# A change to a kernel

A Trainium2 kernel in raw Bass. Each change is traced through the code before it is run; then its result is given, and at the end why.

## The inputs

From the reference program:

~~~python
kernel_name = 'mk_flamingo_gated_d1_seqx_r4_38d104'
~~~

The reference program's inputs, by name, type and shape:

~~~text
x: float32 [32, 128, 512]
ctx_2048: float32 [32, 128, 512]
mask_BxS2_bk0: bool [32, 128]
g_xattn: float32 [1]
g_ffn: float32 [1]
L0_ffn_w_gate: float32 [512, 2048]
L0_ffn_w_up: float32 [512, 2048]
L0_ffn_w_down: float32 [2048, 512]
~~~

## The kernel

This version passes the check below. Parts that the changes do not touch are left out, as marked.

~~~python
from contextlib import ExitStack
import concourse.bass as bass
from concourse import mybir
F32 = mybir.dt.float32
F32R = mybir.dt.float32r
BF16 = mybir.dt.bfloat16
U8 = mybir.dt.uint8
ALU = mybir.AluOpType
ACT = mybir.ActivationFunctionType
AX = mybir.AxisListType
P = 128
B, S, D = 32, 128, 512
M = 128
I = 2048
KC = D // P
GROUP = 4
QS = 4
IQ = I // QS
HALF = 512
TILES = HALF // P
PAIRS = B * S // (2 * HALF)
STEPS = PAIRS * QS
UNITS = 2 * STEPS
BUILT = 2 * QS
PROD = 7
# ... lines 26 to 28 left out
RING = 8
# ... lines 30 to 33 left out
X_TO = (0, 1, 5, 3, 4, 2, 6)
X_AT = {m: i for i, m in enumerate(X_TO)}
CONVERT = {1: (0,), 2: (1,), 3: (2, 3)}
# ... lines 37 to 47 stand in the diff
def flamingo_gated(nc, x, ctx, mask, g_xattn, g_ffn, w_gate, w_up, w_down, out):
    xnT_dram = nc.dram_tensor("xnT_scratch", [PAIRS, P, KC, 2 * HALF], F32).ap()
    x1_dram = nc.dram_tensor("x1_scratch", [B, S, D], F32).ap()
    w_dram = nc.dram_tensor("w_scratch", [BUILT, PROD, P, 8 * P], F32).ap()
    xm_dram = nc.dram_tensor("xm_scratch", [PAIRS - 1, PROD, P, 2, 2, HALF], F32).ap()
    dn_dram = nc.dram_tensor("dn_scratch", [QS, P, 2 * GROUP * D], F32).ap()
    gate_view = w_gate.rearrange("(c p) i -> p c i", p=P)
    up_view = w_up.rearrange("(c p) i -> p c i", p=P)
    raw_dram = nc.dram_tensor("down_scratch", [QS, P, GROUP * D], F32).ap()
    down_view = w_down.rearrange("(q p j) n -> q p (j n)", p=P, j=GROUP)
    out_view = out.rearrange("b s d -> s b d")
    x1_view = x1_dram.rearrange("b s d -> s b d")
    whole = ExitStack()
    with whole:
# ... lines 62 to 64 left out
        class Place:
            def __init__(self, at):
                self.at = at
            def __call__(self, name, shape, dtype, size):
# ... lines 69 to 71 left out
                t = nc.alloc_sbuf_tensor_at(name, shape, dtype, offset=base + self.at)
                self.at += (n + 31) // 32 * 32
                assert self.at <= ARENA, (name, self.at)
# ... lines 75 to 78 left out
        xm = sb("xm", [P, PROD, 2, 2, HALF], F32R, 4)
        w_ring = sb("w_ring", [P, PROD, 2, 2, 2, P], F32R, 4)
# ... lines 81 to 83 left out
        rows = sb("rows", [P, RING, D], F32, 4)
        ffn_gate = sb("ffn_gate", [P, 1], F32, 4)
        shared = sb.at
# ... lines 87 to 120 left out
        hidden = sb("hidden", [P, 2, GROUP, HALF], F32, 4)
        beats = sb("beats", [P, 6, HALF], BF16, 2)
        part = sb("part", [P, 2, HALF], BF16, 2)
        at_hi = sb.at
        h_hi = sb("h_hi", [P, 2, GROUP, HALF], F32R, 4)
        h_lo = sb("h_lo", [P, 2, GROUP, HALF], F32R, 4)
        dn = sb("dn", [P, 2, GROUP, D], F32R, 4)
        x_out = sb("x_out", [P, 2, HALF], F32R, 4)
        h_abs = Place(at_hi)("h_abs", [P, 2, GROUP, HALF], F32, 4)
# ... lines 130 to 152 left out
        x1_stored = [sem(f"x1_stored{k}") for k in range(4)]
# ... lines 154 to 157 left out
        w_loaded = [sem(f"w_loaded{k}") for k in range(PROD)]
# ... lines 159 to 161 left out
        down_copied, dn_raw_loaded, dn_stored, dn_loaded = (
            sem(n) for n in ("down_copied", "dn_raw_loaded", "dn_stored", "dn_loaded"))
        dn_hi_done, dn_lo_done = sem("dn_hi_done"), sem("dn_lo_done")
        made = [sem(f"made{k}") for k in range(PROD)]
        a0_copied, a1_copied, d0_copied = ([sem(f"{n}_copied{e}") for e in range(2)] for n in ("a0", "a1", "d0"))
        c11_done, c12_done, c22_done = ([sem(f"{n}_done{e}") for e in range(2)] for n in ("c11", "c12", "c22"))
        silu0_done, silu1_done = ([sem(f"{n}_done{e}") for e in range(2)] for n in ("silu0", "silu1"))
        h0_done, h1_done = ([sem(f"{n}_done{e}") for e in range(2)] for n in ("h0", "h1"))
        abs_done, beats_done, part_done, diff_done, wins_done, kept_done = (
            sem(n) for n in ("abs_done", "beats_done", "part_done", "diff_done", "wins_done", "kept_done"))
        h_hi_done, h_lo_done = sem("h_hi_done"), sem("h_lo_done")
        y_done, y_added, stored = sem("y_done"), sem("y_added"), sem("stored")
        rows_loaded = [sem(f"rows_loaded{h}") for h in range(2)]
        def x1_row(b):
            return rows[:, b] if b < RING else x1[:, b % 4]
        def load_w_piece(sp, u, blk):
            wait(sp, spread_done, 4 * u + blk)
            view = (gate_view, up_view)[blk // 2]
            q = u // 2
            sp.dma_start(w_raw[:], view[:, 2 * (blk % 2):2 * (blk % 2) + 2, q * IQ:(q + 1) * IQ]
                         ).then_inc(w_raw_loaded, 16)
        def load_x_blk(sp, p, k):
            wait(sp, x_lo_done, 7 * (2 * p + k))
# ... lines 185 to 189 left out
        def spread(act, u, blk):
            act.wait_ge(w_raw_loaded, 16 * (4 * u + blk + 1))
            wait(act, w_lo_done, 7 * u)
            g = u % 2
            nc.scalar.activation(w_blk[:, blk], w_raw[:].rearrange("p c (m j) -> p j c m", j=GROUP)[:, 2 * g:2 * g + 2],
                                 ACT.Copy).then_inc(spread_done, 1)
        def w_high(act, u, k):
            if k in (0, 1, 6):
                act.wait_ge(spread_done, 4 * u + (1, 2, 0, 0, 0, 0, 4)[k])
            else:
                act.wait_ge(sums_done, 4 * u + (0, 0, 3, 1, 2, 4)[k])
            if u > 0:
                act.wait_ge(made[k], 2 * u)
                act.wait_ge(w_stored[k], 16 * u)
            nc.scalar.activation(w_ring[:, k, :, 0], w_blk[:, W_FROM[k]], ACT.Copy).then_inc(w_hi_done, 1)
        def w_low(engine, instructions, u, k):
            engine.wait_ge(w_hi_done, 7 * u + k + 1)
            instructions.tensor_tensor(w_ring[:, k, :, 1], w_blk[:, W_FROM[k]], w_ring[:, k, :, 0].bitcast(F32),
                                       ALU.subtract).then_inc(w_lo_done, 1)
        def w_sum(dve, u, i):
            if i == 0:
                dve.wait_ge(spread_done, 4 * u + 4)
                nc.vector.tensor_tensor(w_blk[:, 4], w_blk[:, 2], w_blk[:, 3], ALU.add).then_inc(sums_done, 1)
            if i == 1:
                dve.wait_ge(sums_done, 4 * u + 1)
                nc.vector.tensor_tensor(w_blk[:, 2], w_blk[:, 0], w_blk[:, 2], ALU.subtract).then_inc(sums_done, 1)
            if i == 2:
                dve.wait_ge(w_lo_done, 7 * u + 1)
                dve.wait_ge(sums_done, 4 * u + 2)
                nc.vector.tensor_tensor(w_blk[:, 0], w_blk[:, 4], w_blk[:, 0], ALU.subtract).then_inc(sums_done, 1)
            if i == 3:
                dve.wait_ge(w_lo_done, 7 * u + 2)
                dve.wait_ge(sums_done, 4 * u + 3)
                nc.vector.tensor_tensor(w_blk[:, 1], w_blk[:, 1], w_blk[:, 0], ALU.subtract).then_inc(sums_done, 1)
# ... lines 224 to 227 left out
        def x_high(act, p, k, i):
# ... lines 229 to 233 left out
            if p > 0:
                wait(act, x_out_stored, 16 * (7 * (n - 2) + i))
            nc.scalar.activation(x_to(p, k, i)[0], x_blk[:, X_FROM[i]], ACT.Copy).then_inc(x_hi_done, 1)
        def x_low(engine, instructions, p, k, i):
            high, low = x_to(p, k, i)
            engine.wait_ge(x_hi_done, 7 * (2 * p + k) + i + 1)
            instructions.tensor_tensor(low, x_blk[:, X_FROM[i]], high.bitcast(F32), ALU.subtract).then_inc(x_lo_done, 1)
        def x_sum(dve, p, k, i):
            n = 2 * p + k
            if i == 3:
                dve.wait_ge(x_lo_done, 7 * n + 1)
                nc.vector.tensor_tensor(x_blk[:, 0], x_blk[:, 1], x_blk[:, 0], ALU.subtract).then_inc(x_sum_done, 1)
            if i == 4:
                dve.wait_ge(x_sum_done, 4 * n + 1)
                nc.vector.tensor_tensor(x_blk[:, 1], x_blk[:, 3], x_blk[:, 1], ALU.subtract).then_inc(x_sum_done, 1)
            if i == 5:
                dve.wait_ge(x_lo_done, 7 * n + 3)
                dve.wait_ge(x_sum_done, 4 * n + 2)
                nc.vector.tensor_tensor(x_blk[:, 3], x_blk[:, 3], x_blk[:, 0], ALU.subtract).then_inc(x_sum_done, 1)
            if i == 6:
# ... lines 254 to 260 stand in the diff
        block = whole.enter_context(nc.Block())
        @block.sync
        def _(sp):
            def load(b):
                wait(sp, av_done, b - RING + 1)
                wait(sp, x1_done, b - RING + 1)
# ... lines 267 to 274 left out
            def x_stored_at(s, point):
                if (at := x_point(s, point)) is not None:
                    store_x(*at)
            def store_w(u, k):
                sp.wait_ge(w_lo_done, 7 * u + k + 1)
                sp.dma_start(w_dram[u, k], w_ring[:, k].rearrange("p e h c m -> p (e h c m)").bitcast(F32)
# ... lines 281 to 289 stand in the diff
                if s < QS:
                    if s == 0:
                        sp.wait_ge(down_copied, 16)
                    else:
# ... lines 294 to 302 stand in the diff
                sp.dma_start(dn_dram[q], dn[:].rearrange("p h j n -> p (h j n)").bitcast(F32)).then_inc(dn_stored, 16)
            def load_xm(p, k):
                sp.wait_ge(made[k], 4 * QS * p)
                if k == 0:
                    sp.wait_ge(x_out_stored, 16 * 14 * p)
                sp.dma_start(xm[:, k].rearrange("p h c n -> p (h c n)").bitcast(F32),
                             xm_dram[p - 1, k].rearrange("p h c n -> p (h c n)")).then_inc(xm_loaded[k], 16)
            def rows_out(p, order):
                h = ORDER[order]
# ... lines 312 to 324 stand in the diff
                    sp.dma_start(mask_in, mask.rearrange("b m -> (b m)").rearrange("(a n) -> a n", a=1)
                                 .to_broadcast([P, B * M])).then_inc(mask_loaded, 16)
                    for n, g in enumerate((g_xattn, g_ffn)):
                        sp.dma_start(gates_in[:, n:n + 1], g.rearrange("(a n) -> a n", a=1)
                                     .to_broadcast([P, 1])).then_inc(gates_loaded, 16)
            load_w_piece(sp, 0, 0)
            for n in range(SLOTS):
                if 0 <= n - 5 < B:
                    if n + 3 < B:
                        load(n + 3)
                    if n - 5 >= RING:
                        sp.wait_ge(x1_done, n - 4)
                        sp.dma_start(x1_dram[n - 5], x1[:, (n - 5) % 4]).then_inc(x1_stored[(n - 5) % 4], 16)
                b = n - LAG
                if b >= 0 and b % TILES == TILES - 1:
                    h = b // TILES
# ... lines 341 to 405 stand in the diff
                    b = B - RING + TILES * h + t
                    sp.dma_start(out_view[:, b], rows[:, TILES * h + t]).then_inc(stored, 16)
            sp.wait_ge(stored, 16 * (2 * (PAIRS - 1) + RING))
        @block.gpsimd
        def _(pool):
# ... lines 411 to 429 left out
            for n in range(SLOTS):
# ... lines 431 to 450 left out
                if n in CONVERT:
                    pool.wait_ge(mask_loaded, 16)
                    for at_m in CONVERT[n]:
# ... lines 454 to 464 stand in the diff
                b = n - 1
                if 0 <= b < B:
                    wait(act, scores_done, b - 1)
# ... lines 468 to 472 left out
                if 0 <= b < B:
                    act.wait_ge(neg_max_done, b + 1)
                    wait(act, pT_done, b - 1)
# ... lines 476 to 478 left out
                if b < B:
                    wait(act, xT_done, b - 1)
# ... lines 481 to 485 left out
                if 0 <= b < B:
                    h = b // TILES
# ... lines 488 to 490 left out
                    if b % TILES == 0:
                        wait(act, xnT_stored[h % 2], 16 * (h // 2))
                    act.wait_ge(nT_done, b + 1)
                    nc.scalar.activation(x1nT[:, h % 2, :, (b % TILES) * P:(b % TILES) * P + P], ps_nT,
                                         ACT.Copy).then_inc(nT_copied, 1)
                b = n - 3
                if 0 <= b < B:
                    act.wait_ge(pT_done, b + 1)
                    wait(act, av_done, b - 1)
                    nc.scalar.activation(probsT[:, b % 2], ps_pT[:, 0:P], ACT.Copy).then_inc(pT_copied, 1)
                if n == 1:
# ... lines 502 to 513 stand in the diff
                act.wait_ge(made[0], 2 * u + e + 1)
                wait(act, h0_done[e], u)
                nc.scalar.activation(cp[:, e, 0], ps_a[e][:], ACT.Copy).then_inc(a0_copied[e], 1)
            def copy_a1(u, e):
                act.wait_ge(made[2], 2 * u + e + 1)
# ... lines 519 to 527 stand in the diff
                nc.scalar.activation(cp[:, e, 0], cp[:, e, 0], ACT.Silu).then_inc(silu0_done[e], 1)
            def silu1(u, e):
                act.wait_ge(c12_done[e], u + 1)
                nc.scalar.activation(cp[:, e, 1], cp[:, e, 1], ACT.Silu).then_inc(silu1_done[e], 1)
# ... lines 532 to 542 stand in the diff
                nc.scalar.activation(dn[:, 0, j], dn[:, 1, j].bitcast(F32), ACT.Copy).then_inc(dn_hi_done, 1)
            def x_high_at(s, point):
                if (at := x_point(s, point)) is not None:
                    x_high(act, *at)
# ... lines 547 to 549 left out
            for k in range(4):
                act.wait_ge(x1_stored[k], 16 * (B - RING) // 4)
# ... lines 552 to 559 stand in the diff
                if s > 0:
# ... lines 561 to 639 stand in the diff
            for n in range(SLOTS):
                if n < B:
# ... lines 642 to 657 left out
                if 0 <= b < B:
                    wait(dve, probs_done, b - 1)
# ... lines 660 to 668 left out
                if 0 <= b < B:
                    dve.wait_ge(out_scale_done, b + 1)
                    dve.wait_ge(av_done, b + 1)
                    if b >= RING + 4:
                        dve.wait_ge(x1_stored[b % 4], 16 * ((b - RING) // 4))
# ... lines 674 to 676 left out
                if 0 <= b < B:
                    wait(dve, nT_done, b - 1)
                    dve.wait_ge(rstd_done[1], b + 1)
                    nc.vector.tensor_scalar(x1n[:, b % 2], x1_row(b), bn_mv[:, 1, b % RING, 0:1],
                                            rstd[:, 1, b % RING:b % RING + 1], ALU.subtract, ALU.mult).then_inc(x1n_done, 1)
# ... lines 682 to 688 left out
                    nc.vector.tensor_scalar(gate_valid[:], valid[:], xattn_gate[:], None, ALU.mult).then_inc(gate_valid_done, 1)
                if n - 1 in W0_AT:
# ... lines 691 to 702 stand in the diff
                dve.wait_ge(made[1], 2 * u + e + 1)
# ... lines 704 to 710 stand in the diff
            def add_c12(u, e):
                dve.wait_ge(made[5], 2 * u + e + 1)
# ... lines 713 to 725 stand in the diff
            def compare(s, order, pairs):
                hs = 2 * s + order
                h = ORDER[order]
# ... lines 729 to 741 stand in the diff
                nc.vector.tensor_tensor(beats[:, 2:4], beats[:, 2:4], beats[:, 0:2], ALU.subtract).then_inc(diff_done, 1)
                nc.vector.tensor_tensor(part[:], part[:], beats[:, PAIR[0, 3]:PAIR[0, 3] + 1].to_broadcast([P, 2, HALF]),
                                        ALU.add)
                dve.wait_ge(diff_done, hs + 1)
# ... lines 746 to 756 stand in the diff
                                                   ALU.mult).then_inc(kept_done, 1)
# ... lines 758 to 764 stand in the diff
                n = TILES * (2 * s + order) + t
                h = ORDER[order]
                dve.wait_ge(y_done, n + 1)
                if s >= QS and s % QS == 0 and t == 0:
                    dve.wait_ge(rows_loaded[h], 16 * (s // QS))
                row = rows[:, TILES * h + t]
# ... lines 771 to 874 stand in the diff
            for t in range(TILES):
                add_y(s, 1, t)
        @block.tensor
        def _(pe):
            pe.wait_ge(ident_done, 1)
            for n in range(SLOTS):
                b = n - 1
                if 0 <= b < B:
                    pe.wait_ge(ctx_in_loaded[b % RING], 16 * (b // RING + 1))
                    wait(pe, cT_copied, b)
                    for c in range(KC):
                        last = nc.tensor.transpose(ps_cT[:, c], ctx_in[:, b % RING, c * P:(c + 1) * P], ident[:])
                    last.then_inc(cT_done, 1)
                    pe.wait_ge(xn_done, b + 1)
                    wait(pe, xT_copied, b)
                    for c in range(KC):
                        last = nc.tensor.transpose(ps_xT[:, c], xn[:, b % 2, c * P:(c + 1) * P], ident[:])
                    last.then_inc(xT_done, 1)
                b = n - 2
                if 0 <= b < B:
                    pe.wait_ge(xT_copied, b + 1)
                    pe.wait_ge(cT_copied, b + 1)
                    wait(pe, neg_scores_done, b - 1)
                    for c in range(KC):
                        last = nc.tensor.matmul(ps_sc[b % 2][:, 0:M], xnT[:, b % 2, c], ctxT[:, b % 2, c],
                                                start=(c == 0), stop=(c == KC - 1))
                    last.then_inc(scores_done, 1)
                b = n - 7
                if 0 <= b < B:
                    pe.wait_ge(x1n_done, b + 1)
                    wait(pe, nT_copied, b)
                    for c in range(KC):
                        last = nc.tensor.transpose(ps_nT[:, c], x1n[:, b % 2, c * P:(c + 1) * P], ident[:])
                    last.then_inc(nT_done, 1)
                b = n - 4
                if 0 <= b < B:
                    pe.wait_ge(pT_copied, b + 1)
                    wait(pe, x1_done, b - 1)
# ... lines 913 to 915 left out
                if 0 <= b < B:
                    pe.wait_ge(probs_done, b + 1)
                    wait(pe, pT_copied, b)
                    nc.tensor.transpose(ps_pT[:, 0:P], probs[:, b % 2], ident[:]).then_inc(pT_done, 1)
            bank = (ps_a, ps_c, ps_a, ps_d, ps_a, ps_d, ps_a)
            def product(u, k, e):
                p = u // (2 * QS)
# ... lines 923 to 930 stand in the diff
                        pe.wait_ge(xm_loaded[k], 16 * p)
                if k == 0:
                    wait(pe, h0_done[e], u)
                    if u == 0:
                        pe.wait_ge((xT_copied, cT_copied)[e], B)
                if k == 1:
                    wait(pe, c11_done[e], u)
# ... lines 938 to 941 left out
                if k == 3:
                    wait(pe, c12_done[e], u)
# ... lines 944 to 951 left out
                to = bank[k][e][:]
                begins = k in (0, 1, 3)
                for c in range(2):
                    nc.tensor.matmul(to, w_ring[:, k, e, 0, c], xm[:, k, 0, c], start=begins and c == 0, stop=False,
                                     skip_group_check=not begins)
                    nc.tensor.matmul(to, w_ring[:, k, e, 0, c], xm[:, k, 1, c], start=False, stop=False,
                                     skip_group_check=not begins)
                    last = nc.tensor.matmul(to, w_ring[:, k, e, 1, c], xm[:, k, 0, c], start=False, stop=c == 1,
                                            skip_group_check=not begins)
                last.then_inc(made[k], 1)
            def down(s, order):
                hs = 2 * s + order
# ... lines 964 to 971 stand in the diff
                    if n < 2:
# ... lines 973 to 984 stand in the diff
                    for e in range(2):
                        product(u, k, e)
                if u >= 2:
                    down(u // 2 - 1, u % 2)
            down(STEPS - 1, 0)
            down(STEPS - 1, 1)
# ... lines 991 to 1005 left out
~~~

## The check

Each version is built for the chip and then run in the instruction-level simulator with its race detector on. The run must end, and the outputs must be finite and agree with the reference within bounds. A version can fail by a data race, a semaphore race, a deadlock, NaN or inf, wrong values, a read of memory that it has not written, or a refusal by the build. The simulator fills memory that was never written with NaN and refuses most reads of bytes that still belong to an earlier tile.

## Change 1, to the kernel above

~~~diff
--- before.py
+++ after.py
@@ -37,11 +37,24 @@
 KEEP = {0: (2, ALU.is_ge, 2.0), 1: (0, ALU.is_ge, 1.0), 2: (1, ALU.is_le, 0.0), 3: (3, ALU.is_le, 1.0)}
 PAIR = {(0, 1): 0, (2, 3): 1, (1, 3): 2, (0, 2): 3, (1, 2): 4, (0, 3): 5}
 ORDER = (1, 0)
-SPREAD0 = {2: 0, 3: 1, 4: 2, 5: 3}
-W0_AT = {6: 0, 7: 1, 9: 2, 10: 3, 11: 4, 12: 5, 13: 6}
-S0_AT = {6: (0, 1), 8: (2,), 9: (3,)}
-SPREAD1 = {15: 0, 16: 1, 17: 2, 18: 3}
-X0_AT = {17 + i: (0, i) for i in range(7)} | {26 + i: (1, i) for i in range(7)}
+PIECE_AT = {4: (0, 1), 7: (0, 2), 10: (0, 3), 13: (1, 0), 21: (1, 1), 24: (1, 2), 27: (1, 3), 30: (2, 0)}
+SPREAD_AT = {3: (0, 0), 6: (0, 1), 9: (0, 2), 12: (0, 3), 20: (1, 0), 23: (1, 1), 26: (1, 2), 29: (1, 3)}
+SUM_AT = {13: ((0, 0), (0, 1)), 14: ((0, 2),), 15: ((0, 3),), 30: ((1, 0), (1, 1))}
+W0_AT = {5: 0, 8: 1, 14: 2, 15: 3, 16: 4, 17: 5, 18: 6}
+X0_AT = {19 + i: (0, i) for i in range(7)} | {29 + i: (1, i) for i in range(7)}
+def weights_of(u):
+    at = u % (2 * QS)
+    return at if u // (2 * QS) % 2 == 0 else 2 * QS - 1 - at
+def tile_of(u, e):
+    return 2 * (weights_of(u) % 2) + e
+def unit_of(s, j):
+    return 2 * s + (j // 2 if s // QS % 2 == 0 else 1 - j // 2)
+def kept_order(s):
+    return (0, 1, 2, 3) if (s + 1) // QS % 2 == 0 else (2, 3, 0, 1)
+def kept_count(s, order, j):
+    return GROUP * (2 * s + order) + kept_order(s).index(j) + 1
+RELOADED = [u for u in range(BUILT, UNITS) if u % BUILT]
+DN_RELOADED = [s for s in range(QS, STEPS) if s % QS]
 def wait(engine, semaphore, value):
     if value > 0:
         engine.wait_ge(semaphore, value)
@@ -254,7 +267,7 @@
                 dve.wait_ge(x_sum_done, 4 * n + 3)
                 nc.vector.tensor_tensor(x_blk[:, 2], x_blk[:, 2], x_blk[:, 3], ALU.subtract).then_inc(x_sum_done, 1)
         def x_point(s, point):
-            n = 5 * (s % QS) + point
+            n = 4 * (s % QS) + point
             if s // QS == PAIRS - 1 or n >= 14:
                 return None
             return s // QS + 1, n // 7, n % 7
@@ -281,9 +294,9 @@
                              ).then_inc(w_stored[k], 16)
             def load_w(u, k):
                 sp.wait_ge(made[k], 2 * u)
-                if u == BUILT:
+                if u == RELOADED[0]:
                     sp.wait_ge(w_stored[k], 16 * BUILT)
-                sp.dma_start(w_ring[:, k].rearrange("p e h c m -> p (e h c m)").bitcast(F32), w_dram[u % BUILT, k]
+                sp.dma_start(w_ring[:, k].rearrange("p e h c m -> p (e h c m)").bitcast(F32), w_dram[weights_of(u), k]
                              ).then_inc(w_loaded[k], 16)
             def load_dn(s):
                 wait(sp, y_done, 2 * TILES * s)
@@ -294,9 +307,9 @@
                         sp.wait_ge(dn_stored, 16 * s)
                     sp.dma_start(dn[:, 1].rearrange("p j n -> p (j n)").bitcast(F32), raw_dram[s]).then_inc(dn_raw_loaded, 16)
                 else:
-                    if s == QS:
+                    if s == DN_RELOADED[0]:
                         sp.wait_ge(dn_stored, 16 * QS)
-                    sp.dma_start(dn[:].rearrange("p h j n -> p (h j n)").bitcast(F32), dn_dram[s % QS]
+                    sp.dma_start(dn[:].rearrange("p h j n -> p (h j n)").bitcast(F32), dn_dram[weights_of(2 * s) // 2]
                                  ).then_inc(dn_loaded, 16)
             def store_dn(q):
                 sp.wait_ge(dn_lo_done, GROUP * (q + 1))
@@ -312,13 +325,14 @@
                 b = RING * p + TILES * h
                 sp.wait_ge(y_added, TILES * (2 * (QS * p + QS - 1) + order + 1))
                 sp.dma_start(out_view[:, b:b + TILES], rows[:, TILES * h:TILES * h + TILES]).then_inc(stored, 16)
-                if p + 1 < PAIRS:
-                    sp.wait_ge(stored, 16 * (2 * p + order + 1))
-                    if p == 0 and order == 0:
-                        for k in range(4):
-                            sp.wait_ge(x1_stored[k], 16 * (B - RING) // 4)
-                    sp.dma_start(rows[:, TILES * h:TILES * h + TILES], x1_view[:, b + RING:b + RING + TILES]
-                                 ).then_inc(rows_loaded[h], 16)
+            def rows_in(p, order):
+                h = ORDER[order]
+                b = RING * p + TILES * h
+                sp.wait_ge(stored, 16 * (2 * (p - 1) + order + 1))
+                if p == 1 and order == 0:
+                    for k in range(4):
+                        sp.wait_ge(x1_stored[k], 16 * (B - RING) // 4)
+                sp.dma_start(rows[:, TILES * h:TILES * h + TILES], x1_view[:, b:b + TILES]).then_inc(rows_loaded[h], 16)
             for b in range(RING):
                 load(b)
                 if b == 1:
@@ -341,65 +355,55 @@
                     sp.wait_ge(nT_copied, b + 1)
                     sp.dma_start(xnT_dram[h // 2, :, :, (h % 2) * HALF:(h % 2) * HALF + HALF], x1nT[:, h % 2]
                                  ).then_inc(xnT_stored[h % 2], 16)
-                if n in SPREAD0 and n - 2 < 3:
-                    load_w_piece(sp, 0, n - 1)
+                if n in PIECE_AT:
+                    load_w_piece(sp, *PIECE_AT[n])
                 if n - 1 in W0_AT:
                     store_w(0, W0_AT[n - 1])
-                if n in SPREAD1:
-                    load_w_piece(sp, 1, SPREAD1[n])
                 if n == 16:
                     load_x_blk(sp, 0, 0)
-                if n == 24:
+                if n == 27:
                     load_x_blk(sp, 0, 1)
             load_x_blk(sp, 1, 0)
-            load_w_piece(sp, 2, 0)
             sp.dma_start(raw_dram, down_view).then_inc(down_copied, 16)
             for s in range(STEPS):
                 p = s // QS
-                u = 2 * s + 1
-                if u < BUILT:
-                    if s > 0:
-                        for blk in range(1, 4):
-                            load_w_piece(sp, u, blk)
-                        if u + 1 < BUILT:
-                            load_w_piece(sp, u + 1, 0)
-                    for k in range(PROD):
-                        store_w(u, k)
-                else:
-                    for k in range(PROD):
-                        load_w(u, k)
-                if 0 < s <= QS:
-                    store_dn(s - 1)
-                if s % QS == 0 and s > 0:
-                    rows_out(p - 1, 0)
-                x_stored_at(s, 0)
-                u = 2 * s + 2
-                if u < BUILT:
-                    x_stored_at(s, 1)
-                    for blk in range(1, 4):
-                        load_w_piece(sp, u, blk)
-                    load_w_piece(sp, u + 1, 0)
-                    x_stored_at(s, 2)
-                    store_w(u, 0)
-                    store_w(u, 1)
-                    x_stored_at(s, 3)
-                    for k in range(2, PROD):
-                        store_w(u, k)
-                else:
-                    for k in range(PROD):
-                        if k in (2, 5):
-                            x_stored_at(s, (k + 1) // 3)
-                        if u < UNITS:
-                            load_w(u, k)
-                        if (s + 1) % QS == 0 and p + 1 < PAIRS:
-                            load_xm(p + 1, k)
-                    x_stored_at(s, 3)
-                x_stored_at(s, 4)
-                if s % QS == 0 and s > 0:
-                    rows_out(p - 1, 1)
+                for half in range(2):
+                    u = 2 * s + half
+                    built = u + 1 < BUILT
+                    if built:
+                        if u > 0:
+                            load_w_piece(sp, u + 1, 1)
+                        x_stored_at(s, 2 * half)
+                        if u > 0:
+                            load_w_piece(sp, u + 1, 2)
+                            load_w_piece(sp, u + 1, 3)
+                            if u + 2 < BUILT:
+                                load_w_piece(sp, u + 2, 0)
+                        x_stored_at(s, 2 * half + 1)
+                        store_w(u + 1, 0)
+                        store_w(u + 1, 1)
+                    else:
+                        for k in range(PROD):
+                            if u + 1 in RELOADED:
+                                load_w(u + 1, k)
+                            elif u + 1 < UNITS:
+                                load_xm(p + 1, k)
+                            if k == 3:
+                                x_stored_at(s, 2 * half)
+                                if s % QS == 1 and p > 0:
+                                    rows_in(p, half)
+                        x_stored_at(s, 2 * half + 1)
+                    if half == 0 and 0 < s <= QS:
+                        store_dn(s - 1)
+                    if half == 1 and (s < QS or s in DN_RELOADED):
+                        load_dn(s)
+                    if built:
+                        for k in range(2, PROD):
+                            store_w(u + 1, k)
+                    if s % QS == 0 and p > 0:
+                        rows_out(p - 1, half)
                 if s % QS == QS - 1 and p < PAIRS - 2:
                     load_x_blk(sp, p + 2, 0)
-                load_dn(s)
             for order, h in enumerate(ORDER):
                 for t in range(TILES):
                     sp.wait_ge(y_added, 2 * TILES * (STEPS - 1) + TILES * order + t + 1)
@@ -454,11 +458,16 @@
                         part_m = slice(at_m * RING * M, (at_m + 1) * RING * M)
                         nc.gpsimd.tensor_scalar(mask_neg[:, part_m], mask_in[:, part_m], -BIG, BIG, ALU.mult,
                                                 ALU.add).then_inc(mask_neg_done, 1)
-            for q in range(QS):
-                for j in range(GROUP):
-                    pool.wait_ge(dn_hi_done, GROUP * q + j + 1)
-                    nc.gpsimd.tensor_tensor(dn[:, 1, j], dn[:, 1, j].bitcast(F32), dn[:, 0, j].bitcast(F32),
-                                            ALU.subtract).then_inc(dn_lo_done, 1)
+            for s in range(QS + 1):
+                if s > 0:
+                    for j in range(GROUP):
+                        pool.wait_ge(dn_hi_done, GROUP * (s - 1) + j + 1)
+                        nc.gpsimd.tensor_tensor(dn[:, 1, j], dn[:, 1, j].bitcast(F32), dn[:, 0, j].bitcast(F32),
+                                                ALU.subtract).then_inc(dn_lo_done, 1)
+                for u in (2 * s + 1, 2 * s + 2):
+                    if u < BUILT:
+                        for k in range(PROD):
+                            w_low(pool, nc.gpsimd, u, k)
         @block.scalar
         def _(act):
             for n in range(SLOTS):
@@ -502,12 +511,10 @@
                     act.wait_ge(gates_loaded, 32)
                     nc.scalar.activation(xattn_gate[:], gates_in[:, 0:1], ACT.Tanh).then_inc(gates_done, 1)
                     nc.scalar.activation(ffn_gate[:], gates_in[:, 1:2], ACT.Tanh).then_inc(gates_done, 1)
-                if n in SPREAD0:
-                    spread(act, 0, SPREAD0[n])
+                if n in SPREAD_AT:
+                    spread(act, *SPREAD_AT[n])
                 if n in W0_AT:
                     w_high(act, 0, W0_AT[n])
-                if n in SPREAD1:
-                    spread(act, 1, SPREAD1[n])
                 if n in X0_AT:
                     x_high(act, 0, *X0_AT[n])
             def copy_a0(u, e):
@@ -519,9 +526,9 @@
                 wait(act, h1_done[e], u)
                 nc.scalar.activation(cp[:, e, 1], ps_a[e][:], ACT.Copy).then_inc(a1_copied[e], 1)
             def copy_d0(u, e):
-                j, s = 2 * (u % 2) + e, u // 2
+                j, s = tile_of(u, e), u // 2
                 act.wait_ge(made[3], 2 * u + e + 1)
-                wait(act, h_lo_done, GROUP * 2 * (s - 1) + j + 1)
+                wait(act, h_lo_done, kept_count(s - 1, 0, j) if s > 0 else 0)
                 nc.scalar.activation(hidden[:, 1, j], ps_d[e][:], ACT.Copy).then_inc(d0_copied[e], 1)
             def silu0(u, e):
                 act.wait_ge(c11_done[e], u + 1)
@@ -532,11 +539,11 @@
             def absolute(s, order, j):
                 h = ORDER[order]
                 wait(act, y_done, TILES * (2 * s + order - 1))
-                act.wait_ge((h0_done, h1_done)[h][j % 2], 2 * s + j // 2 + 1)
+                act.wait_ge((h0_done, h1_done)[h][j % 2], unit_of(s, j) + 1)
                 nc.scalar.activation(h_abs[:, h, j], hidden[:, h, j], ACT.Abs).then_inc(abs_done, 1)
             def h_high(s, order, j):
                 h = ORDER[order]
-                act.wait_ge(kept_done, GROUP * (2 * s + order) + j + 1)
+                act.wait_ge(kept_done, kept_count(s, order, j))
                 nc.scalar.activation(h_hi[:, h, j], hidden[:, h, j], ACT.Copy).then_inc(h_hi_done, 1)
             def dn_high(q, j):
                 act.wait_ge(dn_raw_loaded, 16 * (q + 1))
@@ -552,8 +559,12 @@
             for k in range(2):
                 act.wait_ge(xnT_stored[k], 16 * PAIRS)
             for s in range(STEPS):
+                first, second = (0, 1), (2, 3)
+                if s // QS % 2:
+                    first, second = second, first
                 u = 2 * s
                 building = u + 1 < BUILT
+                tiles = kept_order(s - 1)
                 if s > 0:
                     absolute(s - 1, 1, 0)
                 copy_a0(u, 0)
@@ -561,79 +572,84 @@
                     absolute(s - 1, 1, 1)
                 copy_a0(u, 1)
                 if s > 0:
-                    h_high(s - 1, 0, 0)
-                    h_high(s - 1, 0, 1)
+                    for j in tiles[:2]:
+                        h_high(s - 1, 0, j)
                     absolute(s - 1, 1, 2)
                     absolute(s - 1, 1, 3)
-                    h_high(s - 1, 0, 2)
-                    h_high(s - 1, 0, 3)
-                if 0 < s <= QS:
-                    for j in range(GROUP):
-                        dn_high(s - 1, j)
+                    for j in tiles[2:]:
+                        h_high(s - 1, 0, j)
                 silu0(u, 0)
                 silu0(u, 1)
                 if building and s > 0:
                     spread(act, u + 1, 0)
                 copy_a1(u, 0)
-                if building and s > 0:
-                    spread(act, u + 1, 1)
                 copy_a1(u, 1)
+                x_high_at(s, 0)
+                if 0 < s <= QS:
+                    dn_high(s - 1, 0)
+                    dn_high(s - 1, 1)
                 copy_d0(u, 0)
-                if building and s > 0:
-                    spread(act, u + 1, 2)
+                if 0 < s <= QS:
+                    dn_high(s - 1, 2)
+                    dn_high(s - 1, 3)
                 copy_d0(u, 1)
-                if building and s > 0:
-                    spread(act, u + 1, 3)
                 if building:
+                    if s > 0:
+                        spread(act, u + 1, 1)
                     w_high(act, u + 1, 0)
-                    w_high(act, u + 1, 1)
-                if s > 0:
-                    for j in range(GROUP):
+                if s > 0:
+                    for j in tiles[:2]:
                         h_high(s - 1, 1, j)
                 silu1(u, 0)
                 silu1(u, 1)
                 if building:
+                    if s > 0:
+                        spread(act, u + 1, 2)
+                    w_high(act, u + 1, 1)
+                x_high_at(s, 1)
+                if s > 0:
+                    for j in tiles[2:]:
+                        h_high(s - 1, 1, j)
+                if building:
+                    if s > 0:
+                        spread(act, u + 1, 3)
                     for k in range(2, PROD):
                         w_high(act, u + 1, k)
-                x_high_at(s, 0)
                 u = 2 * s + 1
                 building = u + 1 < BUILT
                 copy_a0(u, 0)
                 copy_a0(u, 1)
-                absolute(s, 0, 0)
-                absolute(s, 0, 1)
+                for j in first:
+                    absolute(s, 0, j)
                 silu0(u, 0)
                 silu0(u, 1)
-                x_high_at(s, 1)
                 if building:
                     spread(act, u + 1, 0)
                 copy_a1(u, 0)
+                copy_a1(u, 1)
+                x_high_at(s, 2)
+                copy_d0(u, 0)
+                copy_d0(u, 1)
                 if building:
                     spread(act, u + 1, 1)
-                copy_a1(u, 1)
-                copy_d0(u, 0)
+                    w_high(act, u + 1, 0)
+                silu1(u, 0)
+                silu1(u, 1)
                 if building:
                     spread(act, u + 1, 2)
-                copy_d0(u, 1)
-                x_high_at(s, 2)
+                    w_high(act, u + 1, 1)
+                for j in second:
+                    absolute(s, 0, j)
+                x_high_at(s, 3)
                 if building:
                     spread(act, u + 1, 3)
-                    w_high(act, u + 1, 0)
-                    w_high(act, u + 1, 1)
-                silu1(u, 0)
-                silu1(u, 1)
-                x_high_at(s, 3)
-                absolute(s, 0, 2)
-                absolute(s, 0, 3)
-                if building:
                     for k in range(2, PROD):
                         w_high(act, u + 1, k)
-                x_high_at(s, 4)
-            for j in range(GROUP):
+            for j in kept_order(STEPS - 1):
                 h_high(STEPS - 1, 0, j)
             for j in range(GROUP):
                 absolute(STEPS - 1, 1, j)
-            for j in range(GROUP):
+            for j in kept_order(STEPS - 1):
                 h_high(STEPS - 1, 1, j)
         @block.vector
         def _(dve):
@@ -691,12 +707,9 @@
                     w_low(dve, nc.vector, 0, W0_AT[n - 1])
                 if n - 1 in X0_AT:
                     x_low(dve, nc.vector, 0, *X0_AT[n - 1])
-                if n in S0_AT:
-                    for i in S0_AT[n]:
-                        w_sum(dve, 0, i)
-                if n == 19:
-                    w_sum(dve, 1, 0)
-                    w_sum(dve, 1, 1)
+                if n in SUM_AT:
+                    for u, i in SUM_AT[n]:
+                        w_sum(dve, u, i)
                 if n + 1 in X0_AT:
                     x_sum(dve, 0, *X0_AT[n + 1])
             def add_c11(u, e):
@@ -704,7 +717,7 @@
                 dve.wait_ge(a0_copied[e], u + 1)
                 nc.vector.tensor_tensor(cp[:, e, 0], ps_c[e][:], cp[:, e, 0], ALU.add).then_inc(c11_done[e], 1)
             def add_c22(u, e):
-                j = 2 * (u % 2) + e
+                j = tile_of(u, e)
                 dve.wait_ge(made[4], 2 * u + e + 1)
                 dve.wait_ge(d0_copied[e], u + 1)
                 nc.vector.tensor_tensor(hidden[:, 1, j], ps_a[e][:], hidden[:, 1, j], ALU.add).then_inc(c22_done[e], 1)
@@ -713,13 +726,13 @@
                 dve.wait_ge(a1_copied[e], u + 1)
                 nc.vector.tensor_tensor(cp[:, e, 1], ps_d[e][:], cp[:, e, 1], ALU.add).then_inc(c12_done[e], 1)
             def gated0(u, e):
-                j = 2 * (u % 2) + e
+                j = tile_of(u, e)
                 dve.wait_ge(made[6], 2 * u + e + 1)
                 dve.wait_ge(silu0_done[e], u + 1)
-                wait(dve, h_lo_done, GROUP * (2 * (u // 2) - 1) + j + 1)
+                wait(dve, h_lo_done, kept_count(u // 2 - 1, 1, j) if u > 1 else 0)
                 nc.vector.tensor_tensor(hidden[:, 0, j], ps_a[e][:], cp[:, e, 0], ALU.mult).then_inc(h0_done[e], 1)
             def gated1(u, e):
-                j = 2 * (u % 2) + e
+                j = tile_of(u, e)
                 dve.wait_ge(silu1_done[e], u + 1)
                 dve.wait_ge(c22_done[e], u + 1)
                 nc.vector.tensor_tensor(hidden[:, 1, j], hidden[:, 1, j], cp[:, e, 1], ALU.mult).then_inc(h1_done[e], 1)
@@ -729,13 +742,12 @@
                 for i, j in pairs:
                     dve.wait_ge(abs_done, GROUP * hs + j + 1)
                     wait(dve, kept_done, GROUP * hs)
-                    last = nc.vector.tensor_tensor(beats[:, PAIR[i, j]], h_abs[:, h, i], h_abs[:, h, j], ALU.is_ge)
-                    if (i, j) == (2, 3):
-                        last.then_inc(beats_done, 1)
-            FIRST, REST = ((0, 1),), ((0, 2), (1, 2), (0, 3), (1, 3), (2, 3))
+                    nc.vector.tensor_tensor(beats[:, PAIR[i, j]], h_abs[:, h, i], h_abs[:, h, j],
+                                            ALU.is_ge).then_inc(beats_done, 1)
+            REST = ((0, 2), (1, 2), (0, 3), (1, 3))
             def count_wins(s, order):
                 hs = 2 * s + order
-                dve.wait_ge(beats_done, hs + 1)
+                dve.wait_ge(beats_done, 6 * (hs + 1))
                 nc.vector.tensor_tensor(part[:, 0], beats[:, PAIR[0, 1]], beats[:, PAIR[0, 2]], ALU.add)
                 nc.vector.tensor_tensor(part[:, 1], beats[:, PAIR[1, 3]], beats[:, PAIR[2, 3]], ALU.add).then_inc(part_done, 1)
                 dve.wait_ge(part_done, hs + 1)
@@ -746,11 +758,11 @@
                 nc.vector.tensor_tensor(beats[:, 2:4], beats[:, 2:4],
                                         beats[:, PAIR[1, 2]:PAIR[1, 2] + 1].to_broadcast([P, 2, HALF]),
                                         ALU.add).then_inc(wins_done, 1)
-            def keep(s, order):
+            def keep(s, order, tiles):
                 hs = 2 * s + order
                 h = ORDER[order]
                 dve.wait_ge(wins_done, hs + 1)
-                for j in range(GROUP):
+                for j in tiles:
                     at, test, bound = KEEP[j]
                     wins = (beats[:, 2], beats[:, 3], part[:, 0], part[:, 1])[at]
                     nc.vector.scalar_tensor_tensor(hidden[:, h, j], wins, bound, hidden[:, h, j], test,
@@ -758,7 +770,7 @@
             def h_low(s, order, j):
                 hs = 2 * s + order
                 h = ORDER[order]
-                dve.wait_ge(h_hi_done, GROUP * hs + j + 1)
+                dve.wait_ge(h_hi_done, kept_count(s, order, j))
                 nc.vector.tensor_tensor(h_lo[:, h, j], hidden[:, h, j], h_hi[:, h, j].bitcast(F32),
                                         ALU.subtract).then_inc(h_lo_done, 1)
             def add_y(s, order, t):
@@ -771,104 +783,93 @@
                 nc.vector.scalar_tensor_tensor(row, ps_y[n % 2][:], ffn_gate[:], row, ALU.mult, ALU.add).then_inc(y_added, 1)
             def x_low_at(s, point):
                 if (at := x_point(s, point)) is not None:
-                    x_sum(dve, *at)
-                    x_low(dve, nc.vector, *at)
+                    p, k, i = at
+                    x_low(dve, nc.vector, p, k, i)
+                    x_sum(dve, p, k, i + 1)
             for s in range(STEPS):
+                first, second = ((0, 1),), ((2, 3),)
+                if s // QS % 2:
+                    first, second = second, first
                 u = 2 * s
                 building = u + 1 < BUILT
-                if s > 0:
-                    keep(s - 1, 0)
+                tiles = kept_order(s - 1)
+                if s > 0:
+                    keep(s - 1, 0, tiles)
                 add_c11(u, 0)
                 add_c11(u, 1)
                 if s > 0:
-                    for j in range(GROUP):
+                    for j in tiles:
                         h_low(s - 1, 0, j)
-                    compare(s - 1, 1, FIRST + REST)
+                    compare(s - 1, 1, first + second + REST)
+                x_low_at(s, 0)
                 add_c22(u, 0)
                 add_c22(u, 1)
                 if s > 0:
                     count_wins(s - 1, 1)
+                    keep(s - 1, 1, tiles[:2])
                 add_c12(u, 0)
                 add_c12(u, 1)
                 if s > 0:
-                    keep(s - 1, 1)
-                    for j in range(GROUP):
+                    for j in tiles[:2]:
                         h_low(s - 1, 1, j)
                 gated0(u, 0)
                 gated1(u, 0)
                 gated0(u, 1)
                 gated1(u, 1)
+                if s > 0:
+                    add_y(s - 1, 0, 0)
+                    keep(s - 1, 1, tiles[2:])
+                    add_y(s - 1, 0, 1)
+                x_low_at(s, 1)
                 if building and s > 0:
                     w_sum(dve, u + 1, 0)
                     w_sum(dve, u + 1, 1)
-                if s > 0:
-                    add_y(s - 1, 0, 0)
                 if building:
-                    w_low(dve, nc.vector, u + 1, 0)
                     w_sum(dve, u + 1, 2)
-                    w_low(dve, nc.vector, u + 1, 1)
                     w_sum(dve, u + 1, 3)
                 if s > 0:
-                    add_y(s - 1, 0, 1)
-                if building:
-                    w_low(dve, nc.vector, u + 1, 2)
-                    w_low(dve, nc.vector, u + 1, 3)
-                if s > 0:
                     add_y(s - 1, 0, 2)
-                if building:
-                    w_low(dve, nc.vector, u + 1, 4)
-                    w_low(dve, nc.vector, u + 1, 5)
-                    w_low(dve, nc.vector, u + 1, 6)
-                if s > 0:
+                    for j in tiles[2:]:
+                        h_low(s - 1, 1, j)
                     add_y(s - 1, 0, 3)
-                x_low_at(s, 0)
                 u = 2 * s + 1
                 building = u + 1 < BUILT
                 add_c11(u, 0)
                 add_c11(u, 1)
-                compare(s, 0, FIRST)
-                x_low_at(s, 1)
+                compare(s, 0, first)
+                x_low_at(s, 2)
                 add_c22(u, 0)
                 add_c22(u, 1)
-                x_low_at(s, 2)
                 add_c12(u, 0)
                 add_c12(u, 1)
-                if building:
-                    w_sum(dve, u + 1, 0)
-                    w_sum(dve, u + 1, 1)
-                    w_low(dve, nc.vector, u + 1, 0)
-                    w_sum(dve, u + 1, 2)
-                    w_low(dve, nc.vector, u + 1, 1)
-                    w_sum(dve, u + 1, 3)
                 gated0(u, 0)
                 gated1(u, 0)
                 gated0(u, 1)
                 gated1(u, 1)
+                if s > 0:
+                    add_y(s - 1, 1, 0)
+                compare(s, 0, REST[:2])
                 x_low_at(s, 3)
                 if s > 0:
-                    add_y(s - 1, 1, 0)
-                compare(s, 0, REST[:3])
-                if s > 0:
                     add_y(s - 1, 1, 1)
-                compare(s, 0, REST[3:])
+                if building:
+                    for i in range(4):
+                        w_sum(dve, u + 1, i)
+                compare(s, 0, REST[2:] + second)
                 if s > 0:
                     add_y(s - 1, 1, 2)
                 count_wins(s, 0)
                 if s > 0:
                     add_y(s - 1, 1, 3)
-                if building:
-                    for k in range(2, PROD):
-                        w_low(dve, nc.vector, u + 1, k)
-                x_low_at(s, 4)
             s = STEPS - 1
-            keep(s, 0)
-            for j in range(GROUP):
+            keep(s, 0, kept_order(s))
+            for j in kept_order(s):
                 h_low(s, 0, j)
-            compare(s, 1, FIRST + REST)
+            compare(s, 1, ((0, 1),) + REST + ((2, 3),))
             count_wins(s, 1)
-            keep(s, 1)
+            keep(s, 1, kept_order(s))
             add_y(s, 0, 0)
-            for j in range(GROUP):
+            for j in kept_order(s):
                 h_low(s, 1, j)
             for t in range(1, TILES):
                 add_y(s, 0, t)
@@ -923,8 +924,8 @@
                 if e == 0:
                     if u < BUILT:
                         pe.wait_ge(w_lo_done, 7 * u + k + 1)
-                    else:
-                        pe.wait_ge(w_loaded[k], 16 * (u - BUILT + 1))
+                    elif u in RELOADED:
+                        pe.wait_ge(w_loaded[k], 16 * (RELOADED.index(u) + 1))
                     if u == 0:
                         pe.wait_ge(x_lo_done, 7 + X_AT[k] + 1)
                     elif u % (2 * QS) == 0:
@@ -964,8 +965,8 @@
                 h = ORDER[order]
                 if s < QS:
                     pe.wait_ge(dn_lo_done, GROUP * (s + 1))
-                else:
-                    pe.wait_ge(dn_loaded, 16 * (s - QS + 1))
+                elif s in DN_RELOADED:
+                    pe.wait_ge(dn_loaded, 16 * (DN_RELOADED.index(s) + 1))
                 for t in range(TILES):
                     n = TILES * hs + t
                     wait(pe, y_added, n - 1)
@@ -973,12 +974,12 @@
                         pe.wait_ge(x1_done, B)
                     at = slice(t * P, (t + 1) * P)
                     to = ps_y[n % 2][:]
-                    for j in range(GROUP):
+                    for at_j, j in enumerate(kept_order(s)):
                         if t == 0:
-                            pe.wait_ge(h_lo_done, GROUP * hs + j + 1)
-                        nc.tensor.matmul(to, h_hi[:, h, j, at], dn[:, 0, j], start=j == 0, stop=False)
+                            pe.wait_ge(h_lo_done, kept_count(s, order, j))
+                        nc.tensor.matmul(to, h_hi[:, h, j, at], dn[:, 0, j], start=at_j == 0, stop=False)
                         nc.tensor.matmul(to, h_hi[:, h, j, at], dn[:, 1, j], start=False, stop=False)
-                        last = nc.tensor.matmul(to, h_lo[:, h, j, at], dn[:, 0, j], start=False, stop=j == GROUP - 1)
+                        last = nc.tensor.matmul(to, h_lo[:, h, j, at], dn[:, 0, j], start=False, stop=at_j == GROUP - 1)
                     last.then_inc(y_done, 1)
             for u in range(UNITS):
                 for k in range(PROD):
~~~

### Trace

1. Diff, in order.
 - Tables: PIECE_AT, SPREAD_AT, SUM_AT, W0_AT and X0_AT reschedule `w_raw`, `w_blk`, `x_blk` in setup. `weights_of`, `tile_of`, `unit_of`, `kept_order`, `kept_count`, RELOADED and DN_RELOADED make odd passes run the weights backwards.
 - `x_point`: four points per step instead of five.
 - SP: `load_w`/`load_dn` sources and first-wait conditions; `rows_in` split from `rows_out` (`stored`, `rows_loaded`); setup pieces; the step loop is rewritten per half.
 - Pool: `w_low` for units 1..7 moves here, between groups of `dn` lows.
 - ACT: waits in `copy_d0`, `absolute`, `h_high`; order of the step loop.
 - DVE: tile indices, `beats_done` six per compare, `keep` by tiles, `x_low` then `x_sum`, new loop order.
 - PE: `w_loaded` and `dn_loaded` counts, tile order in `down`.

2. Setup pieces. `w_raw` has one buffer: SP n=4 loads (0,1) after `spread_done` 1, given by ACT at n=3. Likewise 7/6, 10/9, 13/12, then 21/20 up to 30/29. Spread (1,0) at n=20 waits `w_lo_done` 7; the last low of unit 0 is on DVE at n=19. ACT n=14 runs `w_high(0, 2)`, wanting `sums_done` 3, and DVE n=14 makes it after `w_lo_done` 1 from n=6. `w_high` k=5 at n=17 wants 4, made at n=15. This closes.

3. Who increments `w_lo_done`? DVE for unit 0, Pool from unit 1. Could the two mix? Pool's first low waits `w_hi_done` 8, and that `w_high` waits spreads of unit 1, which waited `w_lo_done` 7. They are ordered. Operands are SBUF only, legal for Pool. Pool's order is units 1, 2, dn 0, units 3, 4, dn 1, ending with dn 3 at s=4, which matches ACT's order of producers.

4. Building loop, s=0. SP half 0 stores unit 1; half 1 issues `load_w_piece(sp, 2, 1)` after `spread_done` 9, then pieces 2, 3, then (3,0). DVE `w_sum(u+1, 2)` waits the Pool low of k=0, whose `w_high` stands before ACT's `silu1`. `w_sum` 3 waits k=1, issued right after `silu1`. For s>0 the DVE sums wait `spread(u+1, 3)`, which follows `h_high(s-1, 1, tiles[2:])`; `keep(s-1, 1, tiles[2:])` precedes those sums. No cycle.

5. `x_point`: n = 4*(s%4)+point covers 0..15 once each, 14 and 15 giving None. `x_low(i)` then `x_sum(i+1)` is the order of setup, where X0_AT at n-1 and n+1 gives the same pair. `x_sum` with 7 matches no printed branch.

6. Reloads. RELOADED starts at 9; unit 8 has `weights_of` 7, already in `w_ring`. `load_w(9, k)` waits `made[k]` 18 and `w_stored[k]` 128. PE counts by `RELOADED.index(u) + 1`. Unit 16 takes 0, as unit 15 did (15: at=7, giving 0). For `dn`, s=4 keeps q=3; DN_RELOADED starts at 5. Consistent.

7. Compare counts in the first pass, s=0..3. `compare(s, 0, first)` with first=((0,1),) waits `abs_done >= 4*hs + 2`. ACT issues `absolute(s, 0, 0)` and `(s, 0, 1)` before `silu0(u, 0)`. That meets it. `REST[:2]` = (0,2),(1,2) wants 4*hs+3, from `second` tiles after `silu1(u, 1)`; by then DVE has passed `add_c12`. The total is 1+2+2+1 = 6 compares, matching `beats_done, 6 * (hs + 1)`.

8. Same place in an odd pass, s=4, hs=8. `if s // QS % 2:` swaps both engines' pairs. DVE has first=((2,3),), ACT has first=(2,3), second=(0,1). Is the wait still met? The unchanged line is `dve.wait_ge(abs_done, GROUP * hs + j + 1)`, with j=3: 32+4 = 36.
 - ACT increments so far: hs 0..7 give 32, the last four in the first half of s=4. `absolute(4, 0, 2)` and `absolute(4, 0, 3)` give 34.
 - The remaining two, `absolute(4, 0, 0)` and `(4, 0, 1)`, stand after `silu1(u, 0)`, `silu1(u, 1)` with u=9.
 - `silu1` begins with `act.wait_ge(c12_done[e], u + 1)`, so `c12_done[0]` must reach 10.
 - The tenth increment is `add_c12(9, 0)` on DVE, which comes after `compare(s, 0, first)` in DVE's order.
 So DVE waits for 36 at abs count 34, and ACT waits for `c12_done[0]` 10 at 9.

9. Can anything else raise `abs_done`? Only `absolute` increments it in the printed code, and ACT issues it in order. Could the two absolutes run early? Their own wait is on `unit_of(4, 0)` = 9, thus `h0_done`/`h1_done` of unit 9, also later on DVE. Neither engine has another path. The wait counts by tile number j while ACT counts by issue order; `h_high`, `h_low` and `down` were given `kept_count`, this line was not.

10. Is step 4 reached? Units 0..8 pass with the even-pass numbers. In s=4's first half, `compare(3, 1, first + second + REST)` wants at most 32, and ACT issues those absolutes 0..3 amid `copy_a0(8, ·)` and `h_high(3, 0, ·)`. For the latter, `kept_order(3)` is (2,3,0,1), and `keep` runs the same tuple before `add_c11`. `kept_count` then follows issue order. So the run arrives at unit 9.

11. SP's remaining suspicion: `rows_out(0, 0)` and `rows_out(0, 1)` both go out at s=4, and `rows_in(1, 0)` at s=5 waits `stored` 16. By the Trainium skill's DMA page completion is not FIFO per issuing engine, and two DMAs in flight sharing a semaphore can fill each other's count. If both are still in flight at that wait, either store could meet it, a semaphore race. It lies in s=5, though: SP must first get past `load_w(11, ·)`, needing products of unit 10, which need ACT and DVE beyond unit 9.

12. Ranking: the cycle at s=4 between DVE's `compare(4, 0, ((2, 3),))` and ACT's `silu1(9, 0)` holds on every schedule and comes before the `stored` wait of s=5. The forecast is a hang there, with the shared `stored` semaphore as the lesser alternative.

Verdict before the run: it deadlocks (chance of passing: 3 in 100).

### Result

The version deadlocked.

~~~text
DeadlockException: Deadlock detected!
simulate(): machine quiescent with 31 timeline(s) still parked — deadlock:
  core 0 I-10006: parked on SemWait { wait: SyncWait { sync_type: semaphore, id: 213, ant_name: Some("c22_done0"), wait_mode: sem_ge_imm, wait_value: Some(10), wait_reg: None }, receive_overhead_ns: 29 }
  core 0 I-13762: parked on SemWait { wait: SyncWait { sync_type: semaphore, id: 96, ant_name: Some("barrier_Pool_Activation_PE_DVE_SP_gather"), wait_mode: sem_ge_imm, wait_value: Some(4), wait_reg: None }, receive_overhead_ns: 8 }
  core 0 I-2995: parked on SemWait { wait: SyncWait { sync_type: semaphore, id: 211, ant_name: Some("c12_done0"), wait_mode: sem_ge_imm, wait_value: Some(10), wait_reg: None }, receive_overhead_ns: 8 }
~~~

## Trying a fix

Step 8 found it: `silu1(9, 0)` is the printed wait for `c12_done0` 10; the `c22_done0` wait for 10 likewise needs `add_c22(9, 0)`, behind the `abs_done` wait for 36. The count must follow issue order. Step 11's shared `stored` wait must count both stores.

~~~diff
--- before.py
+++ after.py
@@ -329,5 +329,5 @@
                 h = ORDER[order]
                 b = RING * p + TILES * h
-                sp.wait_ge(stored, 16 * (2 * (p - 1) + order + 1))
+                sp.wait_ge(stored, 32 * p)
                 if p == 1 and order == 0:
                     for k in range(4):
@@ -741,5 +741,6 @@
                 h = ORDER[order]
                 for i, j in pairs:
-                    dve.wait_ge(abs_done, GROUP * hs + j + 1)
+                    issued = (2, 3, 0, 1) if order == 0 and s // QS % 2 else (0, 1, 2, 3)
+                    dve.wait_ge(abs_done, GROUP * hs + max(issued.index(i), issued.index(j)) + 1)
                     wait(dve, kept_done, GROUP * hs)
                     nc.vector.tensor_tensor(beats[:, PAIR[i, j]], h_abs[:, h, i], h_abs[:, h, j],
~~~

The pair (2, 3) of `compare(4, 0, ...)` now waits for 34, which ACT reaches before `silu0(9, 0)`; the other pairs wait for 35 or 36 after `gated1`. Order 1 keeps its counts, since ACT issues those tiles 0 to 3. `rows_in` waits for 32 * p, and all 2 * p stores are issued one step earlier, so no cycle arises. The odd passes have not run yet, so a fault in their schedule or in left-out waits may remain. Chance of passing: 82 in 100.

The patched version passed the check.

The pass confirms that waits counted by issue order clear the hang. The patch cures that fault and keeps the swapped order. The `stored` hunk was not tested alone. It makes `rows_in(p, 0)` wait for the second store too, giving up that overlap. "must count both stores" is too strong: a semaphore per order would also separate them. The try's "The odd passes have not run yet" is too broad: the hang lay in unit 9, so unit 8, the first of an odd pass, had already run. The patched version was not run on a chip.

## Why change 1 failed

A wait on a counting semaphore has to be counted in the order in which the signalling engine issues: too low a count admits data that is not ready, and too high a count hangs where, as here, the further increments depend on the waiting engine. The rule comes from the code: each engine issues in order and only `absolute` raises `abs_done`. In the kernel before the change, tiles were issued 0 to 3, so j+1 was the right count. A chip would hang too: the Trainium skill's page on debugging hangs lists unsatisfiable semaphore waits as a cause. Not run.

The trace in hindsight. The forecast was right. Steps 8 and 9 decided it.

Step 5 is false in "X0_AT at n-1 and n+1 gives the same pair". In setup, `x_low` of i stands beside `x_sum` of i+2; the step loop pairs i with i+1. The wait `x_lo_done, 7 * n + 1` for i=3 is met either way.

Step 10 is false in "Units 0..8 pass with the even-pass numbers". Unit 8 belongs to the odd pass: `weights_of(8)` is 7, so `tile_of` gives tiles 2 and 3, and `kept_order(3)` is already swapped. Its waits still follow issue order, so the run does reach unit 9.

Step 11's doubt, the shared `stored`, lies beyond the hang, so the failing run never reached it. The patched version waits for `32 * p`, which both stores have to complete. Its pass does not show whether the check would have objected to the old wait.

To carry over. When a change reorders the tiles that one engine signals through a counting semaphore, recompute every wait on it from the issue order, taking the later of all operands read, and trace the first pass in which the order is swapped.
